# Query hi/lo split for later halves moved to the Pool engine, with the x-transpose and q-projection slots rescheduled

A Trainium2 kernel in raw Bass, reviewed for correctness before it was run.

## The reference

~~~python
import numpy as np
import jax
import jax.numpy as jnp
def _softmax(x, axis=-1):
    return jax.nn.softmax(x, axis=axis)
def _gelu(x):
    return jax.nn.gelu(x, approximate=True)
def _silu(x):
    return jax.nn.silu(x)
def _sigmoid(x):
    return jax.nn.sigmoid(x)
def _layernorm(x, axis=-1, eps=1e-05):
    m = jnp.mean(x, axis=axis, keepdims=True)
    v = jnp.var(x, axis=axis, keepdims=True)
    return (x - m) / jnp.sqrt(v + eps)
def _scatter_add(tgt, idx, src, axis=0):
    return tgt.at[idx].add(src)
def _segment_sum(src, seg, n):
    return jax.ops.segment_sum(src, seg, n)
kernel_name = 'mk_xattn_seq_d1_seqx_r4_8824ba'
def setup_inputs(seed: int=0):
    np.random.seed(seed)
    _w = jnp.asarray
    def _rec_inputs():
        import jax
        import jax.numpy as jnp
        _rk = jax.random.key(seed)
        x = -0.000719 + 1.001 * jax.random.normal(jax.random.fold_in(_rk, 1), (8, 512, 320), jnp.float32)
        _lenS = 512 - jax.random.randint(jax.random.fold_in(_rk, 7), (8,), 0, max(1, 512 // 4) + 1, jnp.int32)
        _lenS2 = 64 - jax.random.randint(jax.random.fold_in(_rk, 8), (8,), 0, max(1, 64 // 4) + 1, jnp.int32)
        _ctx_2048P = jax.random.normal(jax.random.fold_in(_rk, 11), (8, 16, 512), jnp.float32)
        _ctx_2048c = jax.random.dirichlet(jax.random.fold_in(_rk, 511), 0.3 * jnp.ones((16,), jnp.float32), (8, 64))
        _ctx_2048t = jnp.einsum('bsk,bkd->bsd', _ctx_2048c, _ctx_2048P)
        _ctx_2048t = _ctx_2048t * jax.lax.rsqrt(jnp.mean(jnp.square(_ctx_2048t)) + 1e-12) * 0.953939
        ctx_2048 = 0.00257118 + 0.99863 * (_ctx_2048t + 0.3 * jax.random.normal(jax.random.fold_in(_rk, 611), (8, 64, 512), jnp.float32))
        fside_S_0 = jax.random.uniform(jax.random.fold_in(_rk, 12), (512,), jnp.float32, 0.0, 0.999706)
        return (x, ctx_2048, fside_S_0)
    x, ctx_2048, fside_S_0 = _rec_inputs()
    def _L0_xattn_setup():
        import jax, jax.numpy as jnp
        import numpy as np
        HEADS = 20
        NUM_TOKENS = 4
        IP_SCALE = 1.0
        SEM_SCALE = 0.5
        RESCALE = 1.0
        EPS = 1e-12
        def _l2norm(x, axis=-1):
            n = jnp.sqrt(jnp.sum(x * x, axis=axis, keepdims=True))
            return x / jnp.maximum(n, EPS)
        key = jax.random.key(seed)
        ks = jax.random.split(key, 10)
        B, S, C = (2, 256, 320)
        T, E = (81, 512)
        inp = {'hidden_states': jax.random.normal(ks[0], (B, S, C), jnp.float32), 'encoder_hidden_states': jax.random.normal(ks[1], (B, T, E), jnp.float32), 'spatial_mask': jax.random.uniform(ks[2], (S,), jnp.float32), 'W_q': jax.random.normal(ks[3], (C, C), jnp.float32) * C ** (-0.5), 'W_k': jax.random.normal(ks[4], (E, C), jnp.float32) * E ** (-0.5), 'W_v': jax.random.normal(ks[5], (E, C), jnp.float32) * E ** (-0.5), 'W_k_ip': jax.random.normal(ks[6], (E, C), jnp.float32) * E ** (-0.5), 'W_v_ip': jax.random.normal(ks[7], (E, C), jnp.float32) * E ** (-0.5), 'W_out': jax.random.normal(ks[8], (C, C), jnp.float32) * C ** (-0.5), 'b_out': jnp.zeros((C,), jnp.float32)}
        return inp
    _L0_xattn_all = _L0_xattn_setup()
    _L0_xattn_in = {k: v for k, v in _L0_xattn_all.items() if k in ('W_q', 'W_k', 'W_v', 'W_k_ip', 'W_v_ip', 'W_out', 'b_out')}
    del _L0_xattn_all
    return {'x': x, 'ctx_2048': ctx_2048, 'fside_S_0': fside_S_0, 'L0_xattn_W_q': _L0_xattn_in['W_q'], 'L0_xattn_W_k': _L0_xattn_in['W_k'], 'L0_xattn_W_v': _L0_xattn_in['W_v'], 'L0_xattn_W_k_ip': _L0_xattn_in['W_k_ip'], 'L0_xattn_W_v_ip': _L0_xattn_in['W_v_ip'], 'L0_xattn_W_out': _L0_xattn_in['W_out'], 'L0_xattn_b_out': _L0_xattn_in['b_out']}
def reference(x, ctx_2048, fside_S_0, L0_xattn_W_q, L0_xattn_W_k, L0_xattn_W_v, L0_xattn_W_k_ip, L0_xattn_W_v_ip, L0_xattn_W_out, L0_xattn_b_out):
    import jax
    import jax.numpy as jnp
    def _L0_xattn_ref(hidden_states, encoder_hidden_states, spatial_mask, W_q, W_k, W_v, W_k_ip, W_v_ip, W_out, b_out):
        import jax, jax.numpy as jnp
        import numpy as np
        HEADS = 20
        NUM_TOKENS = 4
        IP_SCALE = 1.0
        SEM_SCALE = 0.5
        RESCALE = 1.0
        EPS = 1e-12
        def _l2norm(x, axis=-1):
            n = jnp.sqrt(jnp.sum(x * x, axis=axis, keepdims=True))
            return x / jnp.maximum(n, EPS)
        B, S, C = hidden_states.shape
        H = HEADS
        Dh = C // H
        attn_scale = Dh ** (-0.5)
        residual = hidden_states
        text_ehs = encoder_hidden_states[:, :-NUM_TOKENS]
        ip_ehs = encoder_hidden_states[:, -NUM_TOKENS:]
        def heads(x):
            return x.reshape(B, -1, H, Dh).transpose(0, 2, 1, 3)
        q = heads(hidden_states @ W_q)
        k_t = heads(text_ehs @ W_k)
        v_t = heads(text_ehs @ W_v)
        scores_t = jnp.einsum('bhsd,bhtd->bhst', q, k_t) * attn_scale
        probs_t = jax.nn.softmax(scores_t, axis=-1)
        text_out = jnp.einsum('bhst,bhtd->bhsd', probs_t, v_t)
        text_out = text_out.transpose(0, 2, 1, 3).reshape(B, S, C)
        k_ip = heads(ip_ehs @ W_k_ip)
        v_ip = heads(ip_ehs @ W_v_ip)
        attn_scores = jnp.einsum('bhsd,bhnd->bhsn', q, k_ip) * attn_scale
        qsem = jnp.einsum('bhst,bte->bhse', probs_t, text_ehs)
        qsem = _l2norm(qsem)
        ip_n = _l2norm(ip_ehs)
        sem = jnp.einsum('bhse,bne->bhsn', qsem, ip_n)
        sem = jax.lax.stop_gradient(sem)
        fused = attn_scores + SEM_SCALE * sem
        probs_ip = jax.nn.softmax(fused, axis=-1)
        probs_ip = probs_ip * spatial_mask[None, None, :, None]
        ip_out = jnp.einsum('bhsn,bhnd->bhsd', probs_ip, v_ip)
        ip_out = ip_out.transpose(0, 2, 1, 3).reshape(B, S, C)
        out = text_out + IP_SCALE * ip_out
        out = out @ W_out + b_out
        out = out + residual
        return out / RESCALE
    x = _L0_xattn_ref(x, ctx_2048, fside_S_0, L0_xattn_W_q, L0_xattn_W_k, L0_xattn_W_v, L0_xattn_W_k_ip, L0_xattn_W_v_ip, L0_xattn_W_out, L0_xattn_b_out)
    return x
_drawn_inputs = setup_inputs
def setup_inputs(seed=0):
    import zlib
    import numpy as np
    out = dict(_drawn_inputs(seed))
    spreads = {'L0_xattn_b_out': (0.0, 0.1)}
    factors = {}
    for name, (base, spread) in spreads.items():
        noise = np.random.default_rng([zlib.crc32(name.encode()), seed]).standard_normal(out[name].shape)
        drawn = base * np.exp(spread * noise) if base else spread * noise
        out[name] = jnp.asarray(drawn.astype(out[name].dtype))
    for name, factor in factors.items():
        out[name] = (out[name] * factor).astype(out[name].dtype)
    return out
~~~

## The kernel before

This version passed the check below.

Parts that the change does not touch are left out, as marked.

~~~python
import math
from contextlib import ExitStack
import concourse.bass as bass
from concourse import mybir
F32 = mybir.dt.float32
F32R = mybir.dt.float32r
ALU = mybir.AluOpType
ACT = mybir.ActivationFunctionType
AX_X = mybir.AxisListType.X
P = 128
HEADS = 20
NIP = 4
SEM_SCALE = 0.5
EPS = 1e-12
GROUP = 4
DMA = 16
def xattn_kernel(nc, x, ctx_tokens, ip_mask, w_q, w_k, w_v, w_k_ip, w_v_ip, w_out, b_out, out):
    B, S, C = x.shape
    _, TOK, E = ctx_tokens.shape
    T = TOK - NIP
    D = C // HEADS
    SCALE = D ** -0.5
    TILES = S // P
    HALVES = TILES // 2
    HALF = 2 * P
    GROUPS = HEADS // GROUP
    UNITS = TILES * GROUPS
    GROWS = GROUP * D
    EC = E // P
    QC = -(-C // P)
    QROWS = [min(P, C - P * m) for m in range(QC)]
    PAIRS = B // 2
    TABW = TOK + D + 1
    FINW = NIP + D + 1
    ALL_UNITS, ALL_TILES, ALL_HALVES = B * UNITS, B * TILES, B * HALVES
    XRING, YRING, SRING, ARING = 4, TILES, TILES, TILES
    ERING, TRING = 5, 4
    SLEAD, LEAD, TLEAD = 4, 3, 2
    HPC = P // D
    NDIF = NIP - 1
    IPCOLS = HEADS * NDIF
    MASK_COL, ONE_COL = C + IPCOLS, C + IPCOLS + 1
    OUT_ROWS = ONE_COL + 1 - 2 * P
    KM_STEPS, GV_STEPS = GROUPS, 6
    assert TOK * 2 == P and C == 2 * P + 64 and GROWS * 2 == P and B == 8 and TILES == 4
    es = ExitStack()
    with es:
        def sb(name, shape, dt=F32):
            return es.enter_context(nc.sbuf_tensor(name, shape, dt))
        def pb(name, shape):
            return es.enter_context(nc.psum_tensor(name, shape, F32))
        def sem(name):
            return es.enter_context(nc.semaphore(name))
# ... lines 54 to 85 left out
        ip_rn = sb("ip_rn", [B * NIP, 1])
        ktok = sb("ktok", [P, 2, GROUPS, B * TOK], F32R)
        g_sb = sb("g_sb", [P, PAIRS, TOK])
        v_sb = again(place_ctx, PAIRS, C)
        vip_bd = again(place_ctx, QC, B * HPC * NDIF)
        vip_last = again(place_ctx, QC, B)
        u_sb = again(place_w, 6, C)
        u_nat = again(place_ctxT, B, C)
        u_all = sb("u_all", [P, B, 2, C], F32R)
        wv_hi, wv_lo, wk_hi, wk_lo = (
            u_all[:].rearrange("p b s c -> p (b s c)")[:, EC * C * n:EC * C * (n + 1)].rearrange("p (c n) -> p c n", c=EC)
            for n in range(4))
        km = sb("km", [P, 2, GROUPS, 2, GROUP * TOK], F32R)
        ctx_hi = km[:, 1].rearrange("p g s t -> p (g s t)")[:, 0:EC * B * TOK].rearrange("p (c t) -> p c t", c=EC)
        ctx_lo = sb("ctx_lo", [P, EC, B * TOK], F32R)
        tab = sb("tab", [P, 2, HEADS, TABW])
        xh = sb("xh", [P, QC, HALF], F32R)
        xl = sb("xl", [P, QC - 1, HALF], F32R)
        qs = sb("qs", [P, 2, GROUPS, HALF], F32R)
        negmax = sb("negmax", [P, ERING, GROUP])
        e_sb = sb("e_sb", [P, ERING, GROUP * TOK])
        eT = again(place_w, TRING, 2 * P)
        junk = again(place_ctxT, 2, GROUP, TOK)
        quad = sb("quad", [P, 2, HEADS])
        sip = sb("sip", [P, SRING, HEADS, NIP])
        fin = again(place_ctxT, 2, HEADS, FINW)
        guard = sb("guard", [P, 2, HEADS])
        quadc = sb("quadc", [P, 2, HEADS])
        rsum = sb("rsum", [P, 2, HEADS])
# ... lines 115 to 132 left out
        BANKS = [sc_ps[:, 0, :], sc_ps[:, 1, :], et_ps[:, 0, :], et_ps[:, 1, :], gv_ps[:, 0, :], gv_ps[:, 1, :]]
# ... lines 134 to 144 left out
        ip_step, ip_rn_made, ipn_made = sem("ip_step"), sem("ip_rn_made"), sem("ipn_made")
        k_hi, k_lo, v_copied, g_copied, vip_made = (
            sem("k_hi"), sem("k_lo"), sem("v_copied"), sem("g_copied"), sem("vip_made"))
        wo_hi_made, wo_lo_made, u_lo_made = sem("wo_hi_made"), sem("wo_lo_made"), sem("u_lo_made")
        u_hi_made = sem("u_hi_made")
        ctx_hi_made, ctx_lo_made = sem("ctx_hi_made"), sem("ctx_lo_made")
        wv_hi_made, wv_lo_made, wk_hi_made, wk_lo_made = sem("wv_hi_made"), sem("wv_lo_made"), sem("wk_hi_made"), sem("wk_lo_made")
        u_copied, wq_hi_made, wq_lo_made = sem("u_copied"), sem("wq_hi_made"), sem("wq_lo_made")
        u_shared, u_placed = sem("u_shared"), [sem(f"u_placed{b}") for b in range(B)]
        xT_done, xT_hi, xT_lo = sem("xT_done"), sem("xT_hi"), sem("xT_lo")
        q_done, q_hi, q_lo = sem("q_done"), sem("q_hi"), sem("q_lo")
        ip_dif_made = sem("ip_dif_made")
        pool_turn = sem("pool_turn")
        km_made, tab_made = sem("km_made"), sem("tab_made")
        scores_done, max_done, exp_done = sem("scores_done"), sem("max_done"), sem("exp_done")
        eT_done, eT_copied = sem("eT_done"), sem("eT_copied")
        gv_done, quad_done, fin_copied = sem("gv_done"), sem("quad_done"), sem("fin_copied")
        guard_made, quadc_made, rsum_made = sem("guard_made"), sem("quadc_made"), sem("rsum_made")
        lnq_made = sem("lnq_made")
        rnorm_made, semn_made, fused_made = sem("rnorm_made"), sem("semn_made"), sem("fused_made")
        attn_made, ipmax_made, ipd_made, ipe_made = (
            sem("attn_made"), sem("ipmax_made"), sem("ipd_made"), sem("ipe_made"))
        ipsum_made, iprec_made, ipw_made, pip_made = (
            sem("ipsum_made"), sem("iprec_made"), sem("ipw_made"), sem("pip_made"))
        attnT_done, attnT_hi, attnT_lo, out_done, y_made = (
            sem("attnT_done"), sem("attnT_hi"), sem("attnT_lo"), sem("out_done"), sem("y_made"))
        last_done, last_hi, last_lo = sem("last_done"), sem("last_hi"), sem("last_lo")
        LAST_ATTN, LAST_IP, LAST_OUT = BANKS[0], BANKS[1][:, 0:P], BANKS[2][:, 0:C]
        last_attnT, last_attnT_low = xh[:].rearrange("p c t -> p (c t)"), xl[:].rearrange("p c t -> p (c t)")
        out_t = out.rearrange("b (t p) c -> (b t) p c", p=P)
        def x_half(half):
            return x.rearrange("b (h t p) c -> (b h) p t c", p=P, t=2)[half]
        MISC_SLOTS = {0: ("x", 0), 1: ("o", 1), 2: ("x", 1), 3: ("q", 0), 4: ("at", 0),
                      5: ("q", 1), 6: ("o", 0), 8: ("q", 2), 9: ("at", 1)}
        TASK_TILE = {("o", 1): -3, ("at", 0): -2, ("o", 0): -2, ("at", 1): -1}
        def misc_task(u):
            h, hu = divmod(u, UNITS // HALVES)
            kind, n = MISC_SLOTS.get(hu, ("", 0))
            if kind in ("x", "q") and 0 <= h + 1 < ALL_HALVES and u >= 0:
                return kind, n, h + 1
            if kind in ("at", "o") and 0 <= 2 * h + TASK_TILE[kind, n] < ALL_TILES - 1:
                return kind, 0, 2 * h + TASK_TILE[kind, n]
            return "", 0, 0
        MISC_ORDER = [("x", 0, 0), ("x", 1, 0), ("q", 0, 0), ("q", 1, 0), ("q", 2, 0), ("v", 0, 0)]
        MISC_ORDER += [misc_task(u) for u in range(ALL_UNITS + UNITS) if misc_task(u)[0]]
        def misc_bank(task):
            return MISC_ORDER.index(task) % 2
        def bank_released(task):
            at = MISC_ORDER.index(task) - 2
            if at < 0:
                return None
            kind, n, index = MISC_ORDER[at]
            return {"x": (xT_lo, 2 * index + n + 1), "q": (q_lo, 3 * index + n + 1), "v": (v_copied, PAIRS),
                    "at": (attnT_lo, index + 1), "o": (y_made, index + 1)}[kind]
        K_BANKS, U_BANKS = (5, 4, 3), (3, 4, 5, 3, 4, 5)
        def u_batch(u):
            b, s = divmod(u, UNITS)
            return b if s == 12 and b < B else None
        block = es.enter_context(nc.Block())
        @block.sync
        def _(sp):
            for q in range(PAIRS):
                sp.dma_start(ctx_nat[:, q, :], ctx_tokens.rearrange("(q b) t e -> q (b t) e", b=2)[q]).then_inc(in_ctx[q], DMA)
                if q == 0:
# ... lines 209 to 213 left out
            def load_square(nat, w, loaded, copies):
                sp.dma_start(nat[:, 0:QC - 1], w[0:2 * P, :].rearrange("(c p) n -> p c n", p=P)).then_inc(loaded, DMA)
                for row in copies:
                    sp.dma_start(nat[row:row + 64, QC - 1], w[2 * P:C, :]).then_inc(loaded, DMA)
            load_square(wq_nat, w_q, in_wq, (0, 64))
            sp.dma_start(wvip, w_v_ip.rearrange("(c p) n -> p c n", p=P)).then_inc(in_wvip, DMA)
# ... lines 220 to 244 left out
        def _(pool):
# ... lines 246 to 294 left out
            for n in range(GV_STEPS):
                if n == 4:
                    pool.wait_ge(v_copied, 1)
                tab_step(0, n)
            for c in range(GROUPS):
# ... lines 300 to 304 left out
            g.memset(mixed[:, :, ONE_COL:ONE_COL + 1], 1.0).then_inc(consts_made, 1)
            g.memset(mixed[:, :, ONE_COL + 1:QC * P], 0.0).then_inc(consts_made, 1)
            def builds(t, part):
                b, s = divmod(t, TILES)
                if b + 1 >= B:
                    return
                k = 2 * s + part
                if k == 0 and b == 0:
                    pool.wait_ge(v_copied, PAIRS)
                if k == 0 and b > 0:
                    pool.wait_ge(scores_done, UNITS * b)
                    pool.wait_ge(gv_done, UNITS * b)
                for c in ((0,), (1,), (2,), (3,), (4,), (), (), ())[k]:
                    km_step(b + 1, c)
                if k in (5, 7):
                    pool.wait_ge(fused_made, t)
                    pool.sem_inc(pool_turn, 1)
                if k == 6:
                    pool.wait_ge(ipd_made, t - 1)
                    pool.sem_inc(pool_turn, 1)
                for n in ((), (), (), (), (), (0, 1), (2, 3), (4, 5))[k]:
                    tab_step(b + 1, n)
            def tile(t):
                builds(t, 0)
                b1, b2 = (t - 1) % 2, t % 2
                if 0 <= t - 1 < ALL_TILES:
                    pool.wait_ge(rsum_made, t)
                    g.tensor_tensor(mixed[:, (t - 1) % ARING, 0:C].rearrange("p (h d) -> p h d", d=D), fin[:, b1, :, NIP:NIP + D],
                                    rsum[:, b1].unsqueeze(2).to_broadcast([P, HEADS, D]), ALU.mult).then_inc(attn_made, 1)
                if 0 <= t - 2 < ALL_TILES:
                    pool.wait_ge(iprec_made, t - 1)
                    pool.sem_inc(pool_turn, 1)
                    g.tensor_scalar(ipw[:, b2], iprec[:, b2], mask_sb[:, (t - 2) % TILES:(t - 2) % TILES + 1], None,
                                    ALU.mult).then_inc(ipw_made, 1)
# ... lines 339 to 348 left out
                if 0 <= t - 1 < ALL_TILES:
                    pool.wait_ge(ipmax_made, t)
                    g.tensor_tensor(ipd[:, b1], fused[:, b1], ipmax[:, b1].unsqueeze(2).to_broadcast([P, HEADS, NIP]),
                                    ALU.subtract).then_inc(ipd_made, 1)
            for t in range(ALL_TILES + 2):
                tile(t)
        @block.scalar
        def _(act):
            nc.scalar.preload_act_table_set("natural_log_exp_and_others")
            def x_hi(half, n):
                act.wait_ge(xT_done, 2 * half + n + 1)
                ps = mi_ps[:, misc_bank(("x", n, half)), :]
                if n == 0:
                    nc.scalar.copy(xh[:, 0:2, :], ps.rearrange("p (c t) -> p c t", c=2)).then_inc(xT_hi, 1)
                else:
                    nc.scalar.copy(xh[0:64, 2, :], ps[64:P, 0:HALF]).then_inc(xT_hi, 1)
            def q_high(half, m):
                act.wait_ge(q_done, 3 * half + m + 1)
                ps = mi_ps[:, misc_bank(("q", m, half)), :]
                for a in range(QROWS[m] // 64):
                    last = nc.scalar.copy(qs[0:64, half % 2, 2 * m + a, :], ps[64 * a:64 * a + 64, 0:HALF])
                last.then_inc(q_hi, 1)
            def exps(u):
                slot, bank = u % ERING, u % 2
                act.wait_ge(max_done, u + 1)
                for j in range(GROUP):
                    last = nc.scalar.activation(e_sb[:, slot, TOK * j:TOK * j + T], sc_ps[:, bank, TOK * j:TOK * j + T],
                                                ACT.Exp, bias=negmax[:, slot, j:j + 1])
                last.then_inc(exp_done, 1)
            def copy_fin(u):
                t, c = divmod(u, GROUPS)
                act.wait_ge(quad_done, u + 1)
                ps = gv_ps[:, u % 2, 0:GROUP * TABW].rearrange("p (h w) -> p h w", w=TABW)
                nc.scalar.copy(fin[:, t % 2, GROUP * c:GROUP * c + GROUP, :], ps[:, :, TOK - NIP:TABW]).then_inc(fin_copied, 1)
            def copy_eT(u):
                act.wait_ge(eT_done, u + 1)
                nc.scalar.copy(eT[:, u % TRING, :], et_ps[:, u % 2, 0:2 * P]).then_inc(eT_copied, 1)
            for q in range(PAIRS):
                if q % 2 == 0:
                    act.wait_ge(pre_ctxT, q + 1)
                    nc.scalar.copy(ctxT[:, :, P * q:P * q + P],
                                   BANKS[q].rearrange("p (c t) -> p c t", c=EC)).then_inc(ctxT_act, 1)
                else:
                    act.wait_ge(ctxT_dve, q // 2 + 1)
                nc.scalar.copy(ctxM[:, :, P * q:P * q + P].rearrange("p c (b t) -> p c b t", t=TOK)[:, :, :, 0:T],
                               BANKS[q].rearrange("p (c b t) -> p c b t", b=2, t=TOK)[:, :, :, 0:T]).then_inc(ctxM_text, 1)
            x_hi(0, 0)
            x_hi(0, 1)
            act.wait_ge(ctxT_act, 2)
            act.wait_ge(ctxT_dve, 2)
            nc.scalar.copy(ctx_hi, ctxT).then_inc(ctx_hi_made, 1)
            act.wait_ge(in_wv, DMA)
            nc.scalar.copy(wv_hi, wv).then_inc(wv_hi_made, 1)
            act.wait_ge(in_wk, DMA)
            nc.scalar.copy(wk_hi, wk).then_inc(wk_hi_made, 1)
            act.wait_ge(in_wq, 3 * DMA)
            nc.scalar.copy(wq_hi[:], wq_nat[:]).then_inc(wq_hi_made, 1)
            act.wait_ge(in_wo, 2 * DMA)
            nc.scalar.copy(wo_parts[:, 0], wo[:, 0:2]).then_inc(wo_hi_made, 1)
            for q in range(PAIRS - 1):
                act.wait_ge(pre_v, q + 1)
                nc.scalar.copy(v_sb[:, q, :], BANKS[q][:, 0:C]).then_inc(v_copied, 1)
            for m in range(QC):
                act.wait_ge(pre_k, m + 1)
                for a in range(QROWS[m] // 64):
                    for half in range(2):
                        nc.scalar.activation(ktok[64 * half:64 * half + 64, 0, 2 * m + a, :],
                                             BANKS[K_BANKS[m]][64 * a:64 * a + 64, :], ACT.Copy, scale=SCALE).then_inc(k_hi, 1)
                if m > 0:
                    q_high(0, m - 1)
            q_high(0, 2)
            exps(0)
            exps(1)
            act.wait_ge(pre_v, PAIRS)
            nc.scalar.copy(v_sb[:, PAIRS - 1, :], mi_ps[:, 1, 0:C]).then_inc(v_copied, 1)
            copy_eT(0)
            for n in range(6):
                rows = 96 if n < 5 else B
                act.wait_ge(pre_u, n + 1)
                nc.scalar.copy(u_sb[0:rows, n], BANKS[U_BANKS[n]][0:rows, 0:C]).then_inc(u_copied, 1)
            exps(2)
            copy_eT(1)
            def slot(u):
                t, j = divmod(u, GROUPS)
                par = (t - 1) % 2
                if 0 <= u - 2 < ALL_UNITS:
                    copy_fin(u - 2)
                kind, m, index = misc_task(u - 1)
                if kind == "x":
                    x_hi(index, m)
                if kind == "q":
                    q_high(index, m)
                if kind == "at":
                    act.wait_ge(attnT_done, index + 1)
                    nc.scalar.copy(attnT[:], mi_ps[:, misc_bank(("at", 0, index)), 0:QC * P]).then_inc(attnT_hi, 1)
                if j == 3 and 0 <= t - 1 < ALL_TILES:
                    act.wait_ge(quadc_made, t)
                    nc.scalar.activation(lnq[:, par], quadc[:, par], ACT.Ln).then_inc(lnq_made, 1)
                if u + LEAD < ALL_UNITS:
                    exps(u + LEAD)
                if j == 3 and 0 <= t - 1 < ALL_TILES:
                    act.wait_ge(lnq_made, t)
                    nc.scalar.activation(rnorm[:, par], lnq[:, par], ACT.Exp, scale=-0.5).then_inc(rnorm_made, 1)
                if u + TLEAD < ALL_UNITS:
                    copy_eT(u + TLEAD)
                if j == 0 and 0 <= t - 2 < ALL_TILES:
                    act.wait_ge(ipd_made, t - 1)
                    nc.scalar.activation(ipe[:, t % 2], ipd[:, t % 2], ACT.Exp).then_inc(ipe_made, 1)
                b = u_batch(u)
                if b is not None:
                    act.wait_ge(u_shared, 2 * DMA)
                    act.wait_ge(u_placed[b], 4 * DMA)
                    nc.scalar.copy(u_all[0:OUT_ROWS, b, 0], u_nat[0:OUT_ROWS, b]).then_inc(u_hi_made, 1)
            for u in range(ALL_UNITS + GROUPS + 1):
                slot(u)
            act.wait_ge(last_done, 1)
            nc.scalar.copy(last_attnT[:, 0:2 * P], LAST_ATTN[:, 0:2 * P]).then_inc(last_hi, 1)
            act.wait_ge(last_done, 2)
            nc.scalar.copy(last_attnT[:, 2 * P:3 * P], LAST_IP).then_inc(last_hi, 1)
        @block.vector
        def _(dve):
            v = nc.vector
            v.memset(tab[:], 0.0).then_inc(zeros_made, 1)
            def x_low(half, n):
                dve.wait_ge(xT_hi, 2 * half + n + 1)
                ps = mi_ps[:, misc_bank(("x", n, half)), :]
                if n == 0:
                    v.tensor_tensor(xl[:], ps.rearrange("p (c t) -> p c t", c=2), xh[:, 0:2, :].bitcast(F32),
                                    ALU.subtract).then_inc(xT_lo, 1)
                else:
                    v.tensor_tensor(xh[64:P, 2, :], ps[64:P, 0:HALF], xh[0:64, 2, :].bitcast(F32),
                                    ALU.subtract).then_inc(xT_lo, 1)
            def q_low(half, m):
                dve.wait_ge(q_hi, 3 * half + m + 1)
                ps = mi_ps[:, misc_bank(("q", m, half)), :]
                for a in range(QROWS[m] // 64):
                    c = 2 * m + a
                    last = v.tensor_tensor(qs[64:P, half % 2, c, :], ps[64 * a:64 * a + 64, 0:HALF],
                                           qs[0:64, half % 2, c, :].bitcast(F32), ALU.subtract)
                last.then_inc(q_lo, 1)
            def maxima(u):
                t, c = divmod(u, GROUPS)
                dve.wait_ge(scores_done, u + 1)
                ps = sc_ps[:, u % 2, 0:GROUP * TOK].rearrange("p (h t) -> p h t", t=TOK)
                v.tensor_copy(sip[:, t % SRING, GROUP * c:GROUP * c + GROUP, :], ps[:, :, T:TOK])
                v.tensor_reduce(negmax[:, u % ERING, :], ps[:, :, 0:T], AX_X, ALU.max, negate=True).then_inc(max_done, 1)
            def quadratic(u):
                t, c = divmod(u, GROUPS)
                dve.wait_ge(gv_done, u + 1)
                for j in range(GROUP):
                    h = GROUP * c + j
# ... lines 500 to 503 left out
                last.then_inc(quad_done, 1)
            dve.wait_ge(in_ip, DMA)
            v.tensor_tensor_reduce(out=ip_sq[:], in0=ip_nat[:], in1=ip_nat[:], scale=1.0, scalar=0.0,
                                   op0=ALU.mult, op1=ALU.add, accum_out=ip_ss[:]).then_inc(ip_step, 1)
            dve.wait_ge(ip_step, 1)
            v.tensor_scalar(ip_ssc[:], ip_ss[:], EPS * EPS, None, ALU.max).then_inc(ip_step, 1)
            for q in (1, 3):
                dve.wait_ge(pre_ctxT, q + 1)
                v.tensor_copy(ctxT[:, :, P * q:P * q + P], BANKS[q].rearrange("p (c t) -> p c t", c=EC)).then_inc(ctxT_dve, 1)
                if q == 1:
                    dve.wait_ge(ip_rn_made, 1)
                    v.tensor_scalar(ipn[:], ip_nat[:], ip_rn[:], SEM_SCALE, ALU.mult, ALU.mult).then_inc(ipn_made, 1)
            dve.wait_ge(pre_ipn, 1)
            v.tensor_copy(ctxM.rearrange("p c (b t) -> p (c b) t", t=TOK)[:, :, T:TOK],
                          BANKS[5][:, 0:EC * B * NIP].rearrange("p (c n) -> p c n", n=NIP)).then_inc(ctxM_made, 1)
            x_low(0, 0)
            x_low(0, 1)
            dve.wait_ge(ctx_hi_made, 1)
            v.tensor_tensor(ctx_lo[:], ctxT, ctx_hi.bitcast(F32), ALU.subtract).then_inc(ctx_lo_made, 1)
            dve.wait_ge(wv_hi_made, 1)
            v.tensor_tensor(wv_lo, wv, wv_hi.bitcast(F32), ALU.subtract).then_inc(wv_lo_made, 1)
            dve.wait_ge(wk_hi_made, 1)
            v.tensor_tensor(wk_lo, wk, wk_hi.bitcast(F32), ALU.subtract).then_inc(wk_lo_made, 1)
            dve.wait_ge(wq_hi_made, 1)
            v.tensor_tensor(wq_lo[:], wq_nat[:], wq_hi[:].bitcast(F32), ALU.subtract).then_inc(wq_lo_made, 1)
            dve.wait_ge(pre_g, 1)
            for r in range(2):
                v.tensor_copy(g_sb[64 * r:64 * r + 64],
# ... lines 532 to 536 left out
            v.tensor_copy(ip_dif[:, :, :, NDIF:NIP], by_batch[:, :, :, TOK - 1:TOK]).then_inc(ip_dif_made, 1)
            dve.wait_ge(wo_hi_made, 1)
            v.tensor_tensor(wo_parts[:, 1], wo[:, 0:2], wo_parts[:, 0].bitcast(F32), ALU.subtract).then_inc(wo_lo_made, 1)
            for m in range(QC):
                for a in range(QROWS[m] // 64):
                    for half in range(2):
                        c = 2 * m + a
                        dve.wait_ge(k_hi, 2 * c + 2)
                        v.scalar_tensor_tensor(out=ktok[64 * half:64 * half + 64, 1, c, :],
                                               in0=BANKS[K_BANKS[m]][64 * a:64 * a + 64, :], scalar=SCALE,
                                               in1=ktok[64 * half:64 * half + 64, 0, c, :].bitcast(F32),
                                               op0=ALU.mult, op1=ALU.subtract).then_inc(k_lo, 1)
                if m == 1:
                    q_low(0, 0)
# ... lines 551 to 553 left out
            q_low(0, 2)
            dve.wait_ge(pre_vip, 1)
            for m in range(QC):
                hp = QROWS[m] // D
                rows = QROWS[m]
                vip = BANKS[5][0:rows, 32 * m:32 * m + 32].rearrange("p (b n) -> p b n", n=NIP)
                v.tensor_copy(vip_last[0:rows, m, :].unsqueeze(2), vip[:, :, NDIF:NIP])
                v.tensor_tensor(
                    vip_bd[0:rows, m, 0:B * hp * NDIF].rearrange("p (b h n) -> p b h n", h=hp, n=NDIF),
                    vip[:, :, 0:NDIF].unsqueeze(2).to_broadcast([rows, B, hp, NDIF]),
                    head_of_row[0:rows, 0:hp].unsqueeze(1).unsqueeze(3).to_broadcast([rows, B, hp, NDIF]),
                    ALU.mult).then_inc(vip_made, 1)
            maxima(2)
            def attnT_lows(t):
                dve.wait_ge(attnT_hi, t + 1)
                v.tensor_tensor(attnT_low[:], mi_ps[:, misc_bank(("at", 0, t)), 0:QC * P], attnT[:].bitcast(F32),
                                ALU.subtract).then_inc(attnT_lo, 1)
            def add_residual(product, t):
                dve.wait_ge(out_done, t + 1)
                if t >= YRING:
                    dve.wait_ge(y_stored[t % YRING], DMA * (t // YRING))
                v.tensor_tensor(y_sb[:, t % YRING], product, x_nat[:, t // 2 % XRING, t % 2], ALU.add).then_inc(y_made, 1)
            def slot(u):
                t, j = divmod(u, GROUPS)
                before, before2 = 0 <= t - 1 < ALL_TILES, 0 <= t - 2 < ALL_TILES
                par, par2 = (t - 1) % 2, t % 2
                if u + LEAD < ALL_UNITS:
                    maxima(u + LEAD)
                if j == 1 and before2:
                    dve.wait_ge(ipe_made, t - 1)
                    v.tensor_reduce(ipsum[:, par2], ipe[:, par2], AX_X, ALU.add).then_inc(ipsum_made, 1)
                if j == 2 and before:
                    dve.wait_ge(fin_copied, GROUPS * t)
                    ssum = fin[:, par, :, FINW - 1]
                    v.scalar_tensor_tensor(out=guard[:, par], in0=ssum, scalar=EPS * EPS, in1=ssum,
                                           op0=ALU.mult, op1=ALU.mult).then_inc(guard_made, 1)
                if j == 2 and before2:
                    dve.wait_ge(ipsum_made, t - 1)
                    v.reciprocal(iprec[:, par2], ipsum[:, par2]).then_inc(iprec_made, 1)
                if j == 2 and before:
                    dve.wait_ge(guard_made, t)
                    v.tensor_tensor(quadc[:, par], quad[:, par], guard[:, par], ALU.max).then_inc(quadc_made, 1)
                    v.reciprocal(rsum[:, par], ssum).then_inc(rsum_made, 1)
                kind, m, index = misc_task(u - 2)
                if kind == "o":
                    add_residual(mi_ps[:, misc_bank(("o", 0, index)), 0:C], index)
                kind, m, index = misc_task(u - 1)
                if kind == "x" and m == 1:
                    x_low(index, m)
                if 0 <= u - 1 < ALL_UNITS:
                    quadratic(u - 1)
                if j == 4 and before:
                    dve.wait_ge(fused_made, t)
                    v.tensor_reduce(ipmax[:, par], fused[:, par], AX_X, ALU.max).then_inc(ipmax_made, 1)
                if kind == "x" and m == 0:
                    x_low(index, m)
                if kind == "q":
                    q_low(index, m)
                b = u_batch(u - 1)
                if b is not None:
                    dve.wait_ge(u_hi_made, b + 1)
                    v.tensor_tensor(u_all[0:OUT_ROWS, b, 1], u_nat[0:OUT_ROWS, b], u_all[0:OUT_ROWS, b, 0].bitcast(F32),
                                    ALU.subtract).then_inc(u_lo_made, 1)
                if kind == "at":
                    attnT_lows(index)
            for u in range(ALL_UNITS + 2 * GROUPS - 2):
                slot(u)
            dve.wait_ge(last_hi, 1)
            v.tensor_tensor(last_attnT_low[:, 0:2 * P], LAST_ATTN[:, 0:2 * P], last_attnT[:, 0:2 * P].bitcast(F32),
                            ALU.subtract).then_inc(last_lo, 1)
            slot(ALL_UNITS + 2 * GROUPS - 2)
            dve.wait_ge(last_hi, 2)
            v.tensor_tensor(last_attnT_low[:, 2 * P:3 * P], LAST_IP, last_attnT[:, 2 * P:3 * P].bitcast(F32),
                            ALU.subtract).then_inc(last_lo, 1)
            add_residual(LAST_OUT, ALL_TILES - 1)
        @block.tensor
        def _(pe):
            mm, tr = nc.tensor.matmul, nc.tensor.transpose
            def x_transposes(half, n):
                slot = half % XRING
                if n == 0:
# ... lines 635 to 646 left out
            def q_project(half, m):
                if m == 0:
                    pe.wait_ge(xT_lo, 2 * half + 2)
                before = bank_released(("q", m, half))
                if before:
                    pe.wait_ge(*before)
                ps = mi_ps[0:QROWS[m], misc_bank(("q", m, half)), 0:HALF]
                cols = slice(P * m, P * m + QROWS[m])
                steps = [(wq_hi[:, c, cols], xh[:, c, :]) for c in range(3)]
                steps += [(wq_lo[:, c, cols], xh[:, c, :]) for c in range(3)]
                steps += [(wq_hi[:, c, cols], xl[:, c, :]) for c in range(2)]
                for n, (w, xx) in enumerate(steps):
                    last = mm(ps, w, xx, start=n == 0, stop=n == len(steps) - 1)
                last.then_inc(q_done, 1)
            def scores(u):
                t, c = divmod(u, GROUPS)
                half, parity = t // 2, u // UNITS % 2
                if u >= 2:
                    pe.wait_ge(exp_done, u - 1)
                if t % TILES == 0:
                    pe.wait_ge(km_made, KM_STEPS * (u // UNITS) + c + 1)
                if t % 2 == 0 and c % 2 == 0:
                    pe.wait_ge(q_lo, 3 * half + c // 2 + 1)
                q = qs[:, half % 2, c, P * (t % 2):P * (t % 2) + P]
                for part in range(2):
                    last = mm(sc_ps[:, u % 2, 0:GROUP * TOK], q, km[:, parity, c, part, :], start=part == 0, stop=part == 1)
                last.then_inc(scores_done, 1)
            def e_transposes(u):
                pe.wait_ge(exp_done, u + 1)
                if u >= 2:
                    pe.wait_ge(eT_copied, u - 1)
                for r in range(2):
                    last = tr(et_ps[:, u % 2, P * r:P * r + P], e_sb[:, u % ERING, P * r:P * r + P], ident[:])
                last.then_inc(eT_done, 1)
            def table_products(u):
                c, b = u % GROUPS, u // UNITS
                pe.wait_ge(eT_copied, u + 1)
                if u >= 2:
# ... lines 685 to 774 left out
            for m in range(QC):
                if m == 1:
                    pe.wait_ge(g_copied, 2)
                if m == 2:
                    pe.wait_ge(v_copied, PAIRS - 1)
                ps = BANKS[K_BANKS[m]][0:QROWS[m], :].rearrange("p (b t) -> p b t", t=TOK)
                cols = slice(P * m, P * m + QROWS[m])
# ... lines 782 to 795 left out
            pe.wait_ge(k_lo, 4)
            pe.wait_ge(ip_dif_made, 1)
            for m in range(QC):
                for c in range(EC):
                    last = mm(BANKS[5][0:QROWS[m], 32 * m:32 * m + 32].rearrange("p (b n) -> p b n", n=NIP),
                              wvip[:, c, P * m:P * m + QROWS[m]], ip_dif[:, c], start=c == 0, stop=c == EC - 1)
            last.then_inc(pre_vip, 1)
            pe.wait_ge(q_lo, 2)
            v_product(PAIRS - 1, mi_ps[:, 1, :])
            pe.wait_ge(zeros_made, 6)
            e_transposes(0)
            pe.wait_ge(vip_made, QC)
            pe.wait_ge(in_wo, 2 * DMA)
            pe.wait_ge(k_lo, 2 * GROUPS)
            for n in range(5):
                m, part = (n // 2, n % 2) if n < 4 else (2, 0)
                if n > 2:
                    pe.wait_ge(u_copied, n - 2)
                mm(BANKS[U_BANKS[n]][0:96, 0:C], vip_bd[0:QROWS[m], m, 96 * part:96 * part + 96], wo[0:QROWS[m], m, :],
# ... lines 815 to 817 left out
            pe.wait_ge(u_copied, 3)
            for m in range(QC):
                last = mm(BANKS[U_BANKS[5]][0:B, 0:C], vip_last[0:QROWS[m], m, :], wo[0:QROWS[m], m, :],
                          start=m == 0, stop=m == QC - 1)
            last.then_inc(pre_u, 1)
            pe.wait_ge(u_copied, 6)
            e_transposes(1)
            scores(3)
            def slot(u):
                if u + TLEAD < ALL_UNITS:
                    e_transposes(u + TLEAD)
                if u + SLEAD < ALL_UNITS:
                    scores(u + SLEAD)
                kind, n, index = misc_task(u - 1)
                if kind == "o":
                    if index == 0:
                        pe.wait_ge(wo_lo_made, 1)
                    if index % TILES == 0:
                        pe.wait_ge(u_lo_made, index // TILES + 1)
                    out_project(index, 1)
                kind, n, index = misc_task(u)
                early = (kind, n) == ("q", 0)
                if early and u < ALL_UNITS:
                    table_products(u)
                if kind == "x":
                    x_transposes(index, n)
                if kind == "q":
                    q_project(index, n)
                if kind == "at":
                    attn_transposes(index)
                if kind == "o":
                    if index == 0:
                        pe.wait_ge(wo_lo_made, 1)
                    out_project(index, 0)
                if not early and u < ALL_UNITS:
                    table_products(u)
            for u in range(ALL_UNITS + 2 * GROUPS - 2):
                if u == ALL_UNITS + GROUPS + 1:
                    last_attn_transposes()
                slot(u)
            last_products()
_INS = ["x", "ctx_2048", "fside_S_0", "L0_xattn_W_q", "L0_xattn_W_k", "L0_xattn_W_v",
        "L0_xattn_W_k_ip", "L0_xattn_W_v_ip", "L0_xattn_W_out", "L0_xattn_b_out"]
def kernel(**inputs):
# ... lines 862 to 866 left out
    for name in _INS:
        a = _np.ascontiguousarray(inputs[name])
        arrays[f"in_{name}"] = a
        args.append(nc.dram_tensor(f"in_{name}", a.shape, mybir.dt.from_np(a.dtype), kind="ExternalInput").ap())
    out = nc.dram_tensor("out", inputs["x"].shape, F32, kind="ExternalOutput").ap()
# ... lines 872 to 876 left out
~~~

## The change

The change takes work off the Vector engine in the steady loop. For every half after the first, the two full 128-row query chunks are copied once from PSUM to `q_full` by the Scalar engine, and the Pool engine then makes the rounded high part and the low remainder in `qs`. That releases the PSUM bank after one copy. The x transposes now run a further half ahead, with half 1 transposed in the prologue, so that each q projection starts at the head of the half before its own and Pool has time to split it before the scores need it.

~~~diff
--- before.py
+++ after.py
@@ -101,8 +101,9 @@
         tab = sb("tab", [P, 2, HEADS, TABW])
         xh = sb("xh", [P, QC, HALF], F32R)
         xl = sb("xl", [P, QC - 1, HALF], F32R)
         qs = sb("qs", [P, 2, GROUPS, HALF], F32R)
+        q_full = sb("q_full", [P, QC - 1, HALF])
         negmax = sb("negmax", [P, ERING, GROUP])
         e_sb = sb("e_sb", [P, ERING, GROUP * TOK])
         eT = again(place_w, TRING, 2 * P)
         junk = again(place_ctxT, 2, GROUP, TOK)
@@ -152,8 +153,9 @@
         u_copied, wq_hi_made, wq_lo_made = sem("u_copied"), sem("wq_hi_made"), sem("wq_lo_made")
         u_shared, u_placed = sem("u_shared"), [sem(f"u_placed{b}") for b in range(B)]
         xT_done, xT_hi, xT_lo = sem("xT_done"), sem("xT_hi"), sem("xT_lo")
         q_done, q_hi, q_lo = sem("q_done"), sem("q_hi"), sem("q_lo")
+        q_copied, q_part, q_split = sem("q_copied"), sem("q_part"), sem("q_split")
         ip_dif_made = sem("ip_dif_made")
         pool_turn = sem("pool_turn")
         km_made, tab_made = sem("km_made"), sem("tab_made")
         scores_done, max_done, exp_done = sem("scores_done"), sem("max_done"), sem("exp_done")
@@ -173,29 +175,37 @@
         last_attnT, last_attnT_low = xh[:].rearrange("p c t -> p (c t)"), xl[:].rearrange("p c t -> p (c t)")
         out_t = out.rearrange("b (t p) c -> (b t) p c", p=P)
         def x_half(half):
             return x.rearrange("b (h t p) c -> (b h) p t c", p=P, t=2)[half]
-        MISC_SLOTS = {0: ("x", 0), 1: ("o", 1), 2: ("x", 1), 3: ("q", 0), 4: ("at", 0),
-                      5: ("q", 1), 6: ("o", 0), 8: ("q", 2), 9: ("at", 1)}
+        def q_lo_at(m, half):
+            return q_lo, m + 1 if half == 0 else QC + half
+        def q_copied_at(m, half):
+            return q_copied, (QC - 1) * (half - 1) + m + 1
+        def q_split_at(m, half):
+            return q_split, (QC - 1) * (half - 1) + m + 1
+        MISC_SLOTS = {0: ("q", 0), 1: ("o", 1), 3: ("q", 1), 4: ("at", 0), 5: ("q", 2),
+                      6: ("o", 0), 7: ("x", 0), 8: ("x", 1), 9: ("at", 1)}
         TASK_TILE = {("o", 1): -3, ("at", 0): -2, ("o", 0): -2, ("at", 1): -1}
+        TASK_HALF = {"q": 1, "x": 2}
         def misc_task(u):
             h, hu = divmod(u, UNITS // HALVES)
             kind, n = MISC_SLOTS.get(hu, ("", 0))
-            if kind in ("x", "q") and 0 <= h + 1 < ALL_HALVES and u >= 0:
-                return kind, n, h + 1
+            if kind in ("x", "q") and TASK_HALF[kind] <= h + TASK_HALF[kind] < ALL_HALVES:
+                return kind, n, h + TASK_HALF[kind]
             if kind in ("at", "o") and 0 <= 2 * h + TASK_TILE[kind, n] < ALL_TILES - 1:
                 return kind, 0, 2 * h + TASK_TILE[kind, n]
             return "", 0, 0
-        MISC_ORDER = [("x", 0, 0), ("x", 1, 0), ("q", 0, 0), ("q", 1, 0), ("q", 2, 0), ("v", 0, 0)]
+        MISC_ORDER = [("x", 0, 0), ("x", 1, 0), ("q", 0, 0), ("q", 1, 0), ("q", 2, 0), ("v", 0, 0), ("x", 0, 1), ("x", 1, 1)]
         MISC_ORDER += [misc_task(u) for u in range(ALL_UNITS + UNITS) if misc_task(u)[0]]
         def misc_bank(task):
             return MISC_ORDER.index(task) % 2
         def bank_released(task):
             at = MISC_ORDER.index(task) - 2
             if at < 0:
                 return None
             kind, n, index = MISC_ORDER[at]
-            return {"x": (xT_lo, 2 * index + n + 1), "q": (q_lo, 3 * index + n + 1), "v": (v_copied, PAIRS),
+            by_pool = kind == "q" and index > 0 and n < QC - 1
+            return {"x": (xT_lo, 2 * index + n + 1), "q": q_copied_at(n, index) if by_pool else q_lo_at(n, index), "v": (v_copied, PAIRS),
                     "at": (attnT_lo, index + 1), "o": (y_made, index + 1)}[kind]
         K_BANKS, U_BANKS = (5, 4, 3), (3, 4, 5, 3, 4, 5)
         def u_batch(u):
             b, s = divmod(u, UNITS)
@@ -323,10 +333,22 @@
                     pool.wait_ge(ipd_made, t - 1)
                     pool.sem_inc(pool_turn, 1)
                 for n in ((), (), (), (), (), (0, 1), (2, 3), (4, 5))[k]:
                     tab_step(b + 1, n)
+            def split_q(half, m):
+                pool.wait_ge(*q_copied_at(m, half))
+                for a in range(2):
+                    own, other = slice(64 * a, 64 * a + 64), slice(64 - 64 * a, P - 64 * a)
+                    c = 2 * m + a
+                    g.tensor_copy(qs[own, half % 2, c, :], q_full[own, m, :]).then_inc(q_part, 1)
+                    pool.wait_ge(q_part, 2 * (QC - 1) * (half - 1) + 2 * m + a + 1)
+                    last = g.tensor_tensor(qs[other, half % 2, c, :], q_full[own, m, :], qs[own, half % 2, c, :].bitcast(F32),
+                                           ALU.subtract)
+                last.then_inc(q_split, 1)
             def tile(t):
                 builds(t, 0)
+                if t // 2 + 1 < ALL_HALVES:
+                    split_q(t // 2 + 1, t % 2)
                 b1, b2 = (t - 1) % 2, t % 2
                 if 0 <= t - 1 < ALL_TILES:
                     pool.wait_ge(rsum_made, t)
                     g.tensor_tensor(mixed[:, (t - 1) % ARING, 0:C].rearrange("p (h d) -> p h d", d=D), fin[:, b1, :, NIP:NIP + D],
@@ -361,10 +383,15 @@
                 if n == 0:
                     nc.scalar.copy(xh[:, 0:2, :], ps.rearrange("p (c t) -> p c t", c=2)).then_inc(xT_hi, 1)
                 else:
                     nc.scalar.copy(xh[0:64, 2, :], ps[64:P, 0:HALF]).then_inc(xT_hi, 1)
+            def copy_q(half, m):
+                act.wait_ge(q_done, QC * half + m + 1)
+                if half > 1:
+                    act.wait_ge(*q_split_at(m, half - 1))
+                nc.scalar.copy(q_full[:, m, :], mi_ps[:, misc_bank(("q", m, half)), 0:HALF]).then_inc(q_copied, 1)
             def q_high(half, m):
-                act.wait_ge(q_done, 3 * half + m + 1)
+                act.wait_ge(q_done, QC * half + m + 1)
                 ps = mi_ps[:, misc_bank(("q", m, half)), :]
                 for a in range(QROWS[m] // 64):
                     last = nc.scalar.copy(qs[0:64, half % 2, 2 * m + a, :], ps[64 * a:64 * a + 64, 0:HALF])
                 last.then_inc(q_hi, 1)
@@ -420,8 +447,10 @@
             exps(0)
             exps(1)
             act.wait_ge(pre_v, PAIRS)
             nc.scalar.copy(v_sb[:, PAIRS - 1, :], mi_ps[:, 1, 0:C]).then_inc(v_copied, 1)
+            x_hi(1, 0)
+            x_hi(1, 1)
             copy_eT(0)
             for n in range(6):
                 rows = 96 if n < 5 else B
                 act.wait_ge(pre_u, n + 1)
@@ -435,9 +464,11 @@
                     copy_fin(u - 2)
                 kind, m, index = misc_task(u - 1)
                 if kind == "x":
                     x_hi(index, m)
-                if kind == "q":
+                if kind == "q" and m < QC - 1:
+                    copy_q(index, m)
+                if kind == "q" and m == QC - 1:
                     q_high(index, m)
                 if kind == "at":
                     act.wait_ge(attnT_done, index + 1)
                     nc.scalar.copy(attnT[:], mi_ps[:, misc_bank(("at", 0, index)), 0:QC * P]).then_inc(attnT_hi, 1)
@@ -478,9 +509,9 @@
                 else:
                     v.tensor_tensor(xh[64:P, 2, :], ps[64:P, 0:HALF], xh[0:64, 2, :].bitcast(F32),
                                     ALU.subtract).then_inc(xT_lo, 1)
             def q_low(half, m):
-                dve.wait_ge(q_hi, 3 * half + m + 1)
+                dve.wait_ge(q_hi, q_lo_at(m, half)[1])
                 ps = mi_ps[:, misc_bank(("q", m, half)), :]
                 for a in range(QROWS[m] // 64):
                     c = 2 * m + a
                     last = v.tensor_tensor(qs[64:P, half % 2, c, :], ps[64 * a:64 * a + 64, 0:HALF],
@@ -562,8 +593,10 @@
                     vip_bd[0:rows, m, 0:B * hp * NDIF].rearrange("p (b h n) -> p b h n", h=hp, n=NDIF),
                     vip[:, :, 0:NDIF].unsqueeze(2).to_broadcast([rows, B, hp, NDIF]),
                     head_of_row[0:rows, 0:hp].unsqueeze(1).unsqueeze(3).to_broadcast([rows, B, hp, NDIF]),
                     ALU.mult).then_inc(vip_made, 1)
+            x_low(1, 0)
+            x_low(1, 1)
             maxima(2)
             def attnT_lows(t):
                 dve.wait_ge(attnT_hi, t + 1)
                 v.tensor_tensor(attnT_low[:], mi_ps[:, misc_bank(("at", 0, t)), 0:QC * P], attnT[:].bitcast(F32),
@@ -606,9 +639,9 @@
                     dve.wait_ge(fused_made, t)
                     v.tensor_reduce(ipmax[:, par], fused[:, par], AX_X, ALU.max).then_inc(ipmax_made, 1)
                 if kind == "x" and m == 0:
                     x_low(index, m)
-                if kind == "q":
+                if kind == "q" and m == QC - 1:
                     q_low(index, m)
                 b = u_batch(u - 1)
                 if b is not None:
                     dve.wait_ge(u_hi_made, b + 1)
@@ -665,9 +698,10 @@
                     pe.wait_ge(exp_done, u - 1)
                 if t % TILES == 0:
                     pe.wait_ge(km_made, KM_STEPS * (u // UNITS) + c + 1)
                 if t % 2 == 0 and c % 2 == 0:
-                    pe.wait_ge(q_lo, 3 * half + c // 2 + 1)
+                    by_pool = half > 0 and c < GROUPS - 1
+                    pe.wait_ge(*(q_split_at(c // 2, half) if by_pool else q_lo_at(c // 2, half)))
                 q = qs[:, half % 2, c, P * (t % 2):P * (t % 2) + P]
                 for part in range(2):
                     last = mm(sc_ps[:, u % 2, 0:GROUP * TOK], q, km[:, parity, c, part, :], start=part == 0, stop=part == 1)
                 last.then_inc(scores_done, 1)
@@ -801,8 +835,10 @@
                               wvip[:, c, P * m:P * m + QROWS[m]], ip_dif[:, c], start=c == 0, stop=c == EC - 1)
             last.then_inc(pre_vip, 1)
             pe.wait_ge(q_lo, 2)
             v_product(PAIRS - 1, mi_ps[:, 1, :])
+            x_transposes(1, 0)
+            x_transposes(1, 1)
             pe.wait_ge(zeros_made, 6)
             e_transposes(0)
             pe.wait_ge(vip_made, QC)
             pe.wait_ge(in_wo, 2 * DMA)
@@ -835,9 +871,9 @@
                     if index % TILES == 0:
                         pe.wait_ge(u_lo_made, index // TILES + 1)
                     out_project(index, 1)
                 kind, n, index = misc_task(u)
-                early = (kind, n) == ("q", 0)
+                early = (kind, n) == ("x", 1)
                 if early and u < ALL_UNITS:
                     table_products(u)
                 if kind == "x":
                     x_transposes(index, n)
~~~

## The check

The check is the build for the chip, then a run in the instruction-level simulator with its race detector on. The run must end, and the outputs must be finite and agree with the reference within bounds. The ways it can end:

A. it passes
B. a data race: two accesses to the same memory (SBUF, PSUM or DRAM) that nothing orders, a PSUM bank conflict among them
C. a semaphore race: a wait that different increments can meet, or an increment or clear that is not ordered with a wait and can change what the wait sees
D. deadlock or hang: instructions wait on each other for ever, whether the build finds the cycle, the simulator stops, or the run times out
E. NaN or inf turns up in an output or on the way
F. wrong values: finite, but they differ from the reference by more than the check allows
G. a read of memory that was never written or still holds another tile's data, or an access out of bounds
H. the build refuses the kernel: no space, an operand or instruction that the hardware rules do not allow, or a check of the builder such as low-precision accumulation
I. the chip stops the program with an error

## The review, before the run

**Split layout and numerics.** `split_q` puts the high part in `qs[own]` and the remainder in `qs[other]`. For odd groups of halves 1 and up, high and low therefore swap sides compared with half 0. `scores` contracts all 128 rows against both `km` parts. `ktok` is written identically for both 64-row sides in the high and low planes, so the sum is unchanged. This holds provided the unseen `km_step` masks both sides alike. Both Pool inputs of the subtraction start at the same partition; only its output moves by 64.

**Pool ordering.** The subtraction reads what the copy wrote, and `q_part` sits between them. The wait value is 4(half-1)+2m+a+1 against one increment per copy: 1, 2, 3, 4, then 5, which is exact. The a=0 subtraction has no increment of its own. The later `q_split` increment covers it, because Pool cores take instructions in order. The unsynchronised neighbours (a=0 subtraction, a=1 copy) touch disjoint bytes.

**`q_full` reuse.** Scalar writes slot m, Pool reads it, and the next write waits for `q_split_at(m, half - 1)`. Half 1 needs no wait. Each copy fills all 128 rows.

**`qs` reuse.** Parity half%2 was last read by scores of half-2. Those precede `q_project` in PE order, and `q_done`, `q_copied` and Pool follow. Safe.

**Counts.**
- `q_lo` and `q_hi` reach 3 in half 0, then rise by one per half; `QC + half` gives 4 for half 1.
- `q_copied` and `q_split` rise by two per half, and Pool tile t handles (t//2+1, t%2) for t<30, which covers halves 1 to 15.
- Scores wait at c=0 and c=2 on `q_split`, and at c=4 on `q_lo`. Groups 1 and 3 come from the same splits.
- Each new semaphore has one producing engine.

**Banks.** The prologue order gives x(1) indices 6 and 7, so banks 0 and 1. `v` keeps index 5 and its hard-coded bank 1. The steady order is q0, o1, q1, at0, q2, o0, x0, x1, at1. Two places back gives: q1 waits for q0's copy, at0 for `y_made`, q2 for q1's copy, x0 for `q_lo`, x1 for `y_made`. Each names the last reader of that bank.

**`xh`/`xl`.** The q projections for half h+1 run in slots 10h, 10h+3 and 10h+5. The next x transposes are in slots 10h+7 and 10h+8, and both writers follow `xT_done`. The following q0 waits for `xT_lo`, produced by slot 10h+9.

**Deadlock, steady loop.**
- Pool tile 2h waits for q0's copy (ACT slot 10h+1), which needs PE slot 10h and, through `ipd_made`, only Pool tile 2h-1.
- PE slot 10h+8 needs split (h+1,1), after Pool tile 2h. That tile ends on DVE slot 10h+4, which needs PE slot 10h+3.
- x1 waits for `y_made` from DVE slot 10h+8, which needs scores and the output product already issued in PE slot 10h+7.
- The x ring slot for half h+2 frees with tile 2h-3, at DVE slot 10h+3, before its use at 10h+7.

**Deadlock, prologue.** `x_transposes(1, 0)` waits for `q_lo` 3, and `x_transposes(1, 1)` for `v_copied` 4. The latter needs `exps(1)`, hence `scores(1)`. DVE reaches `vip_made` only after its first maxima and `q_low(0, 2)`, so both inputs must already be issued before the PE point that waits for `vip_made`. ACT runs both `x_hi` calls before `copy_eT(0)` and DVE both `x_low` calls before `maxima(2)`, which matches PE order. The omitted sync code must load x half 1 before waiting on `u_copied`; the old slot 0 already wanted it early.

**Edges.** `misc_task` rejects negative units through `TASK_HALF`. The last x and q halves stop at 15. `MISC_ORDER` has no duplicates.

**Space and build.** `q_full` adds 2 KiB per partition to a crowded SBUF. A rough sum with guesses for the hidden tensors stays just under 208 KiB.

Least trusted: `split_q`, for the 64-partition move on Pool and the memory of `q_full`; then the x half 1 load order.

A 0.75, B 0.05, C 0.02, D 0.06, E 0.01, F 0.03, G 0.01, H 0.06, I 0.01
Forecast: A.

## The result

The version failed with a data race.

~~~text
RaceCondition: Serialization hazard (Pool instruction with Q7 core 0 reading SBUF partitions 64-79 then Pool instruction with Q7 core 4 reading SBUF partitions 64-79): the earlier instruction is Pool instruction #38 and engine Pool is only synchronized with Pool instructions through #37 when the current instruction issues; two Q7 cores both reading, or both writing, the same 16 SBUF partitions at the same time can corrupt data and hang the Pool engine (seen on trn2 hardware). Make the Pool engine wait for the earlier instruction's completion before it issues the current one.
Earlier instruction:
I-266 :  PL TensorTensor wait:S[q_part]>=2 out=[dt.float32r@qs_set+1536:[[2560, 64], [1, 256]]] in=[dt.float32@q_full_set+32768:[[512, 64], [1, 256]], dt.float32@qs_set+165376:[[2560, 64], [1, 256]]] op=AluOpType.subtract  update:S[q_split]++1
Current instruction:
I-267 :  PL TensorTensor out=[dt.float32r@km_set+3072:[[5120, 128], [1, 512]]] in=[dt.float32r@ktok_set+576:[[5120, 128], [2560, 2], [0, 4], [1, 64]], dt.float32@group_mask_set:[[4, 128], [0, 2], [1, 4], [0, 64]]] op=AluOpType.mult  update:S[km_made]++1
~~~

## The repair

A later version passed the same check. Against the failing version:

~~~diff
--- before.py
+++ after.py
@@ -330,26 +330,28 @@
                     pool.wait_ge(fused_made, t)
                     pool.sem_inc(pool_turn, 1)
                 if k == 6:
                     pool.wait_ge(ipd_made, t - 1)
                     pool.sem_inc(pool_turn, 1)
                 for n in ((), (), (), (), (), (0, 1), (2, 3), (4, 5))[k]:
                     tab_step(b + 1, n)
             def split_q(half, m):
                 pool.wait_ge(*q_copied_at(m, half))
+                done = 4 * (QC - 1) * (half - 1) + 4 * m
                 for a in range(2):
                     own, other = slice(64 * a, 64 * a + 64), slice(64 - 64 * a, P - 64 * a)
                     c = 2 * m + a
                     g.tensor_copy(qs[own, half % 2, c, :], q_full[own, m, :]).then_inc(q_part, 1)
-                    pool.wait_ge(q_part, 2 * (QC - 1) * (half - 1) + 2 * m + a + 1)
-                    last = g.tensor_tensor(qs[other, half % 2, c, :], q_full[own, m, :], qs[own, half % 2, c, :].bitcast(F32),
-                                           ALU.subtract)
-                last.then_inc(q_split, 1)
+                    pool.wait_ge(q_part, done + 2 * a + 1)
+                    g.tensor_tensor(qs[other, half % 2, c, :], q_full[own, m, :], qs[own, half % 2, c, :].bitcast(F32),
+                                    ALU.subtract).then_inc(q_part, 1)
+                    pool.wait_ge(q_part, done + 2 * a + 2)
+                pool.sem_inc(q_split, 1)
             def tile(t):
                 builds(t, 0)
                 if t // 2 + 1 < ALL_HALVES:
                     split_q(t // 2 + 1, t % 2)
                 b1, b2 = (t - 1) % 2, t % 2
                 if 0 <= t - 1 < ALL_TILES:
                     pool.wait_ge(rsum_made, t)
                     g.tensor_tensor(mixed[:, (t - 1) % ARING, 0:C].rearrange("p (h d) -> p h d", d=D), fin[:, b1, :, NIP:NIP + D],
                                     rsum[:, b1].unsqueeze(2).to_broadcast([P, HEADS, D]), ALU.mult).then_inc(attn_made, 1)
~~~

## Which parts matter

Each of these was run through the same check:

- only the part of the repair at lines 339 to 339 (from `for a in range(2):`) of the failing version: failed with a data race, as before

## Why

**The fault.** It is in `split_q`, in the last instruction of the call and what follows it:

`last = g.tensor_tensor(qs[other, half % 2, c, :], q_full[own, m, :], qs[own, half % 2, c, :].bitcast(F32), ALU.subtract)`
`last.then_inc(q_split, 1)`

This subtraction reads one block of 64 partitions and writes the other. Nothing makes Pool wait for it before Pool issues its next instruction. `q_split` is waited on by the Scalar engine (`copy_q`) and by PE (`scores`), never by Pool.

**Reading the message.**
- A `q_full` row is 2 × 256 = 512 elements, so input offset 32768 is partition 64 with m = 0.
- A `qs` row is 2 × 5 × 256 = 2560 elements, so 165376 = 64 × 2560 + 1536, again partition 64.
- 1536 = 1280 + 256, which is parity 1 and c = 1. The output, `qs_set+1536`, starts at partition 0.
- I-266 is therefore the a = 1 subtraction of a call with m = 0. Its wait `q_part>=2` equals 4(half−1) + 2·0 + 1 + 1 only for half 1, so this is `split_q(1, 0)`, called in `tile(0)`.
- In I-267, `km_set+3072` = 2560 + 512 is parity 1 and c = 1. `ktok_set+576` = 512 + 64 is c = 1 and batch 1. It is batch 1's mask product for group 1, which the table in `builds` places at k = 1. It covers all 128 partitions.

The tool puts core 0 on partitions 64-79 in I-266, whose inputs start at partition 64 and whose output starts at partition 0, and core 4 on them in the unshifted I-267. The wait `q_part>=2` covers the a = 1 copy, which fits "only synchronized with Pool instructions through #37". Nothing covers #38, so both cores may read the same 16 partitions at once. The two instructions share no data. The clash is over who reads the partitions.

The a = 0 subtraction also has no wait behind it. Its successor, the a = 1 copy, works in the upper half, and the tool did not stop there.

**The repair.** Each subtraction now does `.then_inc(q_part, 1)` and is followed by `pool.wait_ge(q_part, done + 2 * a + 2)`. For a = 1 this holds Pool until the shifted subtraction has finished, which is what the message asks for. It is a real ordering and does not merely silence the check. The copy's wait becomes `done + 2 * a + 1`, since a call now makes four increments. `done` rises by 4 per call and 8 per half, so the values are exact. `pool.sem_inc(q_split, 1)` is sound because it stands behind the final wait.

The run of one part, which adds only the `done` line, failed as before. `done` is unused there, so that line alone orders nothing.

A smaller repair would keep the old code and add `pool.wait_ge(*q_split_at(m, half))` after `last.then_inc(q_split, 1)`. Not run.

**Not settled.** No run shows whether the a = 0 wait is needed. Nor do the runs show whether the tool assigns cores by output partition or by position within the instruction; both fit the message. The failing run stopped in tile 0, so the later calls were not shown racing.

## On a chip

Possibly: the tool message says two Q7 cores reading the same 16 partitions at once "can corrupt data and hang the Pool engine (seen on trn2 hardware)", and that message is the only source for this read-against-read harm. The Trainium skill's "GPSIMD Engine Reference" supports the overlap itself, since a core starts the next Pool instruction once its own share is done. No run on a chip is shown.

## The review in hindsight

The step that fell short is: "The unsynchronised neighbours (a=0 subtraction, a=1 copy) touch disjoint bytes." The sentence is true of the pair it names, but the review tested only that unsynchronised pair. The second pair, the a = 1 subtraction and whatever Pool issues after `split_q` returns, was never examined.

The test was also the wrong one for this hazard. It asked whether bytes overlap, as for a read after a write. It did not ask which core reads which partitions when `qs[other, ...]` is written from `q_full[own, ...]`, 64 partitions away.

The printed code showed the exposure, though the rule it breaks is known here from the tool message alone. No `pool.wait_ge` names `q_split`. In `tile(t)` for t of at least 1, the next visible Pool instruction after `split_q` is the `mixed` product over all 128 partitions. It stands behind `pool.wait_ge(rsum_made, t)`, which counts Vector work for the previous tile and does not follow the split. The pair that actually raced ends in an instruction whose place in `tile` is among the lines left out, but the same shape was in view.

The review did name "`split_q`, for the 64-partition move on Pool" as least trusted, which was the right place. It gave no mechanism there, put only 0.05 on B, and forecast a pass.

## What to carry to other kernels

When work moves to the Pool engine and an instruction's input and output start in different partitions, list the Pool instructions before and after it that no wait separates from it and ask which Q7 core touches which 16 partitions in each. Disjoint bytes or read-only sharing do not clear the pair: the check refuses two cores reading the same 16 partitions when nothing orders the two instructions. A semaphore that only other engines wait on does not by itself hold Pool back, so a shifted Pool instruction needs a Pool wait that follows its completion, or an explicit Pool drain, before a Pool instruction in which other cores also read the 16 partitions it reads, or also write those it writes.
